# A change to a kernel

A Trainium2 kernel in raw Bass. Each change is traced through the code before it is run; then its result is given, and at the end why.

## The inputs

From the reference program:

~~~python
kernel_name = 'mk_gnn_resnorm_d2_gnn_r32_d7b6f4'
~~~

The reference program's inputs, by name, type and shape:

~~~text
x: float32 [3125, 64]
src: int32 [100000]
dst: int32 [100000]
edge_attr_16: float32 [100000, 16]
L0_gnn_W_att: float32 [64, 16]
L0_gnn_W_i: float32 [64, 64]
L0_gnn_b_i: float32 [64]
L0_gnn_W_j: float32 [64, 64]
L0_gnn_b_j: float32 [64]
L0_gnn_W_v: float32 [64, 64]
L0_gnn_b_v: float32 [64]
L0_gnn_res_dense_W: float32 [3, 64, 64]
L0_gnn_res_dense_b: float32 [3, 64]
L0_gnn_res_res_W: float32 [3, 64, 64]
L0_gnn_res_res_b: float32 [3, 64]
L0_gnn_gate: float32 [64]
L1_gnn_l1_wq: float32 [64, 128]
L1_gnn_l1_bq: float32 [128]
L1_gnn_l1_wk: float32 [64, 128]
L1_gnn_l1_bk: float32 [128]
L1_gnn_l1_wv: float32 [64, 128]
L1_gnn_l1_bv: float32 [128]
L1_gnn_l1_ws: float32 [64, 64]
L1_gnn_l1_bs: float32 [64]
L1_gnn_l2_wq: float32 [64, 128]
L1_gnn_l2_bq: float32 [128]
L1_gnn_l2_wk: float32 [64, 128]
L1_gnn_l2_bk: float32 [128]
L1_gnn_l2_wv: float32 [64, 128]
L1_gnn_l2_bv: float32 [128]
L1_gnn_l2_ws: float32 [64, 64]
L1_gnn_l2_bs: float32 [64]
~~~

## The kernel

This version passes the check below. Parts that the changes do not touch are left out, as marked.

~~~python
from contextlib import ExitStack
import concourse.bass as bass
from concourse import mybir
N = 3125
E = 100000
F = 64
R = 16
P = 125
NT = N // P
EJ = E // P
G = 8
NG = EJ // G
HALF = (NT + 1) // 2
HC = HALF * P
LC = HC // 5
BLK = 2
D = BLK * P
NC = -(-NT // BLK)
ND = NC * D
QC = ND // 10
FILLS = 20
FILL = -(-(N * ND + P) // (128 * FILLS))
RING = 5
BANKS = 6
LAG = 5
LOG_LAG = 3
ACCS = G
BIG = 1e30
FLOOR = -1e20
HEADS = 2
EXP_LN_SET = 6
VW = F + 1
ATT = NC * NT
def build(nc, x, src, dst, edge_attr, W_att, W_i, b_i, W_j, b_j, W_v, b_v, rd_W, rd_b, rr_W, rr_b, gate,
# ... lines 35 to 37 left out
    i32 = mybir.dt.int32
    ALU = mybir.AluOpType
    ACT = mybir.ActivationFunctionType
    AX = mybir.AxisListType.X
    layers = [(wq1, bq1, wk1, bk1, wv1, bv1, ws1, bs1), (wq2, bq2, wk2, bk2, wv2, bv2, ws2, bs2)]
    xj_dram = nc.dram_tensor("xj_rows", [N, F], f32, kind="Internal").ap()
    acc_dram = [nc.dram_tensor(f"message_sums{u}", [N + P, F], f32, kind="Internal").ap() for u in range(ACCS)]
    cnt_dram = nc.dram_tensor("edge_counts", [128 * FILLS * FILL, 1], f32, kind="Internal").ap()
    cnt_fills = cnt_dram.rearrange("(p a b) o -> p a (b o)", p=128, a=FILLS)
    cnt_rows = cnt_dram[0:N * ND, :].rearrange("(t p d) o -> p t (d o)", p=P, t=NT)
    log_dram = nc.dram_tensor("log_counts", [NT, P, ND], f32, kind="Internal").ap()
    ctx = ExitStack()
    with ctx:
        ctx.enter_context(nc.allow_non_contiguous_dma(reason="short bias columns"))
        def sb(name, cols, dt=f32):
            return ctx.enter_context(nc.sbuf_tensor(name, [128, cols], dt))
        sems = {}
        def sem(name):
            if name not in sems:
                sems[name] = ctx.enter_context(nc.semaphore(name))
            return sems[name]
        T = sb("scores", 2 * NT * HEADS * D)
# ... lines 60 to 70 left out
        CL = sb("counts_and_logs", 2 * RING * D)
        qct = sb("q_chunk", HEADS * D)
        WL = sb("layer_weights", 2 * (128 + 128 + 192))
        BC = sb("bias_columns", 12)
        ident = sb("identity", 128)
        identh = sb("identity16", 128, f16)
        small = sb("small", 192)
        halfc = sb("half_column", 1)
        kh = sb("keys16", 2 * G, f16)
        PS = ctx.enter_context(nc.psum_tensor("PS", [128, 8, 512], f32))
        def grid(t, a, off=0, b=None, parts=128):
            return t[0:parts, off:off + a * b].rearrange("p (a b) -> p a b", b=b)
        X = Xt[0:P, :].rearrange("p (j h f) -> p j h f", h=2, f=F)
        X1 = grid(X1t, NT, 0, F, P)
        H = grid(Ht, NT, 0, F, P)
        SK = grid(SKt, NT, 0, F, P)
        BD = grid(SKt, 9, 0, 128)
        BDraw = grid(T, 9, 0, 128)
        xT2 = O1t[:, 0:HC]
        M = kTt[:, 0:HC]
        Z = qTt[:, 0:HC]
        LG = Vt[:, 0:HC]
        XA = hTt[:, 0:HC]
        XJ = T[:, 1200:1200 + HC]
        XJn = grid(T, NT + 1, 3000, F, P)
        zero_tile = T[0:P, 5000:5000 + 26 * F]
        cfill = T[:, 21000:21000 + FILL]
        at = [7000]
        def take(n):
            at[0] += n
            return at[0] - n
        o = take(EJ)
        src_i = T[0:P, o:o + EJ].bitcast(i32)
        o = take(EJ)
        dst_i = T[0:P, o:o + EJ].bitcast(i32)
        SelS = grid(T, G, take(G * P), P, P)
        SelD = grid(T, G, take(G * P), P, P)
        SelP = grid(T, G, take(G * P), P, P)
        tmpP = grid(T, G, take(G * P), P, P)
        tmpS = grid(T, G, take(G * P), P, P)
        gx = [T[0:P, o:o + G * F] for o in (take(G * F), take(G * F))]
        msg = grid(T, G, take(G * F), F, P)
        cm = [T[0:P, o:o + G * F] for o in (take(G * F), take(G * F))]
        f8 = [T[0:P, o:o + G * R] for o in (take(G * R), take(G * R))]
        o = take(P)
        fT = T[:, o:o + P]
        o = take(G * F)
        Wblk = T[:, o:o + G * F]
        o = take(P)
        low = T[0:P, o:o + P]
        o = take(R)
        Watt = T[0:F, o:o + R]
        o = take(F)
        WattT = T[0:R, o:o + F]
        assert at[0] <= 21000
        sc = [0]
        def col(n, parts=P):
            sc[0] += n
            assert sc[0] <= 160
            return small[0:parts, sc[0] - n:sc[0]]
        srcf, dstf, tS, tC, base, sumC, preS, preP = (col(G) for _ in range(8))
        dcur = [col(G).bitcast(i32) for _ in range(2)]
        sidx = [col(G).bitcast(i32) for _ in range(2)]
        cidx = [col(G).bitcast(i32) for _ in range(2)]
        cnt = [col(G) for _ in range(2)]
        trash_i = col(2).bitcast(i32)
        trash = col(2)
        srch, dsth = kh[0:P, 0:G], kh[0:P, G:2 * G]
        ACC = [grid(T, NT, u * NT * F, F, P) for u in range(ACCS)]
        AGG = X
        Tt = T[0:P, :].rearrange("p (b i h d) -> p b i h d", b=2, i=NT, h=HEADS)
        RM = Rt[0:P, :].rearrange("p (h d) -> p h d", h=HEADS)
        MB = MBt[0:P, :].rearrange("p (h d) -> p h d", h=HEADS)
# ... lines 144 to 147 left out
        V = Vt[0:P, :].rearrange("p (t h c) -> p t h c", t=NT, h=HEADS)
        AO = [hTt[0:VW, :], O1t[0:VW, :]]
# ... lines 150 to 156 left out
        def wq_(l):
            return WL[:, l * 448:l * 448 + 128]
        def wk_(l):
            return WL[:, l * 448 + 128:l * 448 + 256]
        def wv_(l):
            return WL[:, l * 448 + 256:l * 448 + 448]
# ... lines 163 to 167 left out
        def qk_bank(n):
            return PS[:, n % BANKS, 0:QC]
        def product(stage, a):
            return PS[:, (5 * stage + a) % 8, 0:LC]
        def cols(v, a):
            return v[:, a * LC:(a + 1) * LC]
        def five(v):
            return v.rearrange("p (a b) -> p a b", a=5)
        fe = edge_attr.rearrange("(p j) r -> p (j r)", p=P)
        block = ctx.enter_context(nc.Block())
        @block.sync
        def _(sp):
# ... lines 180 to 191 left out
                for i, b in ((4, rd_b), (7, rr_b)):
                    sp.dma_start(BC[q, i:i + 3], b.rearrange("k f -> f k")).then_inc(sem("weights_loaded"), 16)
            sp.dma_start(Watt, W_att).then_inc(sem("watt_loaded"), 16)
            sp.dma_start(src_i, src.rearrange("(p j) -> p j", p=P)).then_inc(sem("edges_loaded"), 16)
            sp.dma_start(dst_i, dst.rearrange("(p j) -> p j", p=P)).then_inc(sem("edges_loaded"), 16)
            sp.wait_ge(sem("fills_set"), 2)
            for u in range(ACCS):
                sp.dma_start(acc_dram[u].rearrange("(p t) f -> p (t f)", p=P), zero_tile).then_inc(sem("sums_cleared"), 16)
            for a in range(3, FILLS):
                if a == 5:
                    sp.wait_ge(sem("xj_stored"), 16)
                    for u in range(2):
                        sp.wait_ge(sem(f"f_loaded{u}"), 16)
                sp.dma_start(cnt_fills[:, a, :], cfill).then_inc(sem("counts_cleared"), 16)
            sp.wait_ge(sem("weights_cleared"), 1)
            for l, (wq, bq, wk, bk, wv, bv, ws, bs) in enumerate(layers):
                for w, b, dest in ((wq, bq, wq_(l)), (wk, bk, wk_(l)), (wv, bv, wv_(l)[:, 0:128]), (ws, bs, wv_(l)[:, 128:192])):
                    sp.dma_start(dest[0:F, :], w).then_inc(sem("layer_weights"), 16)
                    sp.dma_start(dest[F:F + 1, :], b.rearrange("(o f) -> o f", o=1)).then_inc(sem("layer_weights"), 16)
            def load_f(g, u):
                sp.wait_ge(sem("fT_in_psum"), g - 1)
                sp.dma_start(f8[u], fe[:, bass.ds(g * (G * R), G * R)]).then_inc(sem(f"f_loaded{u}"), 16)
            with sp.Fori(1, NG // 2) as k:
                for u in range(2):
                    load_f(2 * k + u, u)
            for u in range(ACCS):
                sp.wait_ge(sem(f"sum_added{u}"), 16 * NG)
                sp.dma_start(ACC[u], acc_dram[u][0:N, :].rearrange("(t p) f -> p t f", p=P)).then_inc(sem(f"sums_loaded{u}"), 16)
            sp.wait_ge(sem("count_added"), 16 * EJ)
            for l in range(2):
                if l:
                    for r in range(RING):
                        sp.wait_ge(sem(f"log_stored{r}"), 16 * ATT // RING)
                def settled():
                    sp.sem_inc(sem("sync_waited"), 1)
                def load(c, i):
                    n = l * ATT + c * NT + i
                    r = i % RING
                    if not (isinstance(n, int) and n < RING):
                        sp.wait_ge(sem("scored"), n - RING + 1)
                        settled()
                        if l == 0:
                            sp.wait_ge(sem(f"log_stored{r}"), 16 * (NT // RING) * c + 16 * (i // RING))
                        settled()
                    src_rows = log_dram.rearrange("t p d -> p t d") if l else cnt_rows
                    sp.dma_start(Cb[r], src_rows[:, i, bass.ds(c * D, D)]).then_inc(sem(f"count_loaded{r}"), 16)
                def store(c, i):
                    n = l * ATT + c * NT + i
                    sp.wait_ge(sem("masked"), n + 1)
                    settled()
                    sp.dma_start(log_dram[i, :, bass.ds(c * D, D)], Cb[i % RING]).then_inc(sem(f"log_stored{i % RING}"), 16)
                def chunk(c):
                    for i in range(NT + 3):
                        if i < NT:
                            load(c, i)
                        if l == 0 and i >= 3:
                            store(c, i - 3)
# ... lines 249 to 255 left out
        def _(pool):
            nc.gpsimd.memset(BDraw, 0.0).then_inc(sem("bd_zeroed"), 1)
            nc.gpsimd.memset(ident[:, :], 0.0).then_inc(sem("ident_zeroed"), 1)
            pool.wait_ge(sem("ident_zeroed"), 1)
            nc.gpsimd.affine_select(out=ident[:, :], in_=ident[:, :], compare_op=ALU.not_equal, fill=1.0, base=0,
                                    pattern=[[-1, 128]], channel_multiplier=1).then_inc(sem("ident_ready"), 1)
            nc.gpsimd.memset(zero_tile, 0.0).then_inc(sem("fills_set"), 1)
            nc.gpsimd.memset(cfill, -0.5).then_inc(sem("fills_set"), 1)
            nc.gpsimd.memset(WL[:, :], 0.0).then_inc(sem("weights_cleared"), 1)
            nc.gpsimd.memset(Wblk, 0.0).then_inc(sem("wblk_zeroed"), 1)
            nc.gpsimd.memset(low, 1.0).then_inc(sem("low_set"), 1)
            pool.wait_ge(sem("low_set"), 1)
            nc.gpsimd.affine_select(out=low, in_=low, compare_op=ALU.is_gt, fill=0.0, base=0,
                                    pattern=[[-1, P]], channel_multiplier=1).then_inc(sem("low_ready"), 1)
            nc.gpsimd.iota(trash_i[:, 0:1], pattern=[[0, 1]], base=N, channel_multiplier=1).then_inc(sem("trash_iota"), 1)
            nc.gpsimd.iota(trash_i[:, 1:2], pattern=[[0, 1]], base=N * ND, channel_multiplier=1).then_inc(sem("trash_iota"), 1)
            def settled():
                pool.sem_inc(sem("pool_waited"), 1)
            def gather(g, u, s):
                pool.indirect_dma_start(gx[u][:, s * F:(s + 1) * F], None, xj_dram,
                                        bass.IndirectOffsetOnAxis(ap=dcur[u][:, s:s + 1], axis=0)
                                        ).then_inc(sem(f"gathered{u}"), 16)
            def scatter(g, u, s):
                pool.wait_ge(sem(f"sum_added{s}"), 16 * g)
                settled()
                pool.indirect_dma_start(acc_dram[s], bass.IndirectOffsetOnAxis(ap=sidx[u][:, s:s + 1], axis=0),
                                        cm[u][:, s * F:(s + 1) * F], None, compute_op=ALU.add
                                        ).then_inc(sem(f"sum_added{s}"), 16)
                pool.wait_ge(sem("count_added"), 16 * G * g + 16 * s)
                settled()
                pool.indirect_dma_start(cnt_dram, bass.IndirectOffsetOnAxis(ap=cidx[u][:, s:s + 1], axis=0),
                                        cnt[u][:, s:s + 1], None, compute_op=ALU.add
                                        ).then_inc(sem("count_added"), 16)
            def group(g, u, gathers, scatters):
                if gathers:
                    pool.wait_ge(sem("targets_staged"), g + 1)
                if scatters:
                    pool.wait_ge(sem("combined"), g - 1)
                    pool.wait_ge(sem("indexed"), g - 1)
                settled()
                for s in range(G):
                    if gathers:
                        gather(g, u, s)
                    if scatters:
                        scatter(g - 2, u, s)
            pool.wait_ge(sem("xj_stored"), 16)
            for u in range(2):
                group(u, u, True, False)
            pool.wait_ge(sem("sums_cleared"), 16 * ACCS)
            pool.wait_ge(sem("counts_cleared"), 16 * FILLS)
            for u in range(2):
                group(2 + u, u, True, True)
# ... lines 308 to 312 left out
            for l in range(2):
                if l == 0:
                    pool.wait_ge(sem("y_ready"), 5)
                    nc.gpsimd.memset(hTt[F:128, :], 0.0).then_inc(sem("hT_zeroed"), 1)
                    pool.wait_ge(sem("hT_zeroed"), 1)
                else:
                    pool.wait_ge(sem("att_block"), 9 * l)
                nc.gpsimd.memset(hTt[F:F + 1, :], 1.0).then_inc(sem("hT_cleared"), 1)
                def shift(c, b, i):
                    if i == 0:
                        pool.wait_ge(sem("max_spread"), l * NC + c + 1)
                    nc.gpsimd.tensor_tensor(Tt[:, b, i], Tt[:, b, i], MB, ALU.subtract).then_inc(sem("shifted"), 1)
# ... lines 325 to 331 left out
        def _(act):
            ssp_n, lin_n = [0], [0]
            def load_exp_ln():
                act.add_instruction(mybir.InstLoadActFuncSet(name=nc.get_next_instruction_name(), engine=mybir.EngineType.Activation, act_func_set_id=EXP_LN_SET, ins=[], outs=[]))
# ... lines 336 to 339 left out
            def ssp(z):
                k = ssp_n[0]
                ssp_n[0] += 1
                act.wait_ge(sem("ssp_done"), k)
                nc.scalar.activation(LG, z, ACT.Abs).then_inc(sem("ssp_abs"), 1)
                act.wait_ge(sem("ssp_abs"), k + 1)
                nc.scalar.activation(LG, LG, ACT.Exp, scale=-1.0).then_inc(sem("ssp_exp"), 1)
                act.wait_ge(sem("ssp_exp"), k + 1)
                nc.scalar.activation(LG, LG, ACT.Ln, scale=0.5, bias=halfc[:, :]).then_inc(sem("ssp_ln"), 1)
            def lin_bias(b):
                lin_n[0] += 1
                act.wait_ge(sem("lin_done"), lin_n[0])
                act.wait_ge(sem("ssp_done"), ssp_n[0])
                nc.scalar.activation(five(Z), lin5, ACT.Identity, bias=BC[:, b:b + 1]).then_inc(sem("lin_used"), 1)
                act.wait_ge(sem("lin_used"), lin_n[0])
# ... lines 355 to 363 left out
            act.wait_ge(sem("watt_in_psum"), 1)
            nc.scalar.activation(WattT, PS[0:R, 7, 0:F], ACT.Copy).then_inc(sem("wattT_copied"), 1)
            lin_bias(1)
            ssp(Z)
            act.wait_ge(sem("xj_in_psum"), 1)
            for h in range(2):
                nc.scalar.activation(XJn[:, HALF * h:HALF * h + 12, :].rearrange("p (a b) f -> p a b f", a=3),
                                     PS[0:P, 0:3, :].rearrange("p a (b h f) -> p a b h f", h=2, f=F)[:, :, :, h, :],
                                     ACT.Copy).then_inc(sem("xj_part"), 1)
                nc.scalar.activation(XJn[:, HALF * h + 12, :], PS[0:P, 3, F * h:F * h + F], ACT.Copy).then_inc(sem("xj_part"), 1)
            act.wait_ge(sem("xj_part"), 4)
            act.dma_start(xj_dram.rearrange("(t p) f -> p t f", p=P), XJn[:, 0:NT, :]).then_inc(sem("xj_stored"), 16)
            act.wait_ge(sem("wblk_zeroed"), 1)
            act.wait_ge(sem("wattT_copied"), 1)
            for j in range(G):
                act.dma_start(Wblk[R * j:R * j + R, F * j:F * j + F], WattT).then_inc(sem("wblk_ready"), 16)
            for u in range(2):
                act.dma_start(f8[u], fe[:, u * G * R:(u + 1) * G * R]).then_inc(sem(f"f_loaded{u}"), 16)
            lin_bias(0)
            ssp(Z)
            def edge_group(g, u, first):
                act.wait_ge(sem("fT_in_psum"), g + 1)
                act.wait_ge(sem("g_in_psum"), g)
                nc.scalar.activation(fT, PS[:, 4, 0:P], ACT.Copy).then_inc(sem("fT_copied"), 1)
                act.wait_ge(sem("comb_in_psum"), g + 1)
                if not first:
                    for s in range(ACCS):
                        act.wait_ge(sem(f"sum_added{s}"), 16 * (g - 1))
                nc.scalar.activation(cm[u], PS[0:P, 6, :], ACT.Copy).then_inc(sem("combined"), 1)
            for u in range(2):
                edge_group(u, u, True)
            with act.Fori(1, NG // 2) as k:
# ... lines 396 to 416 left out
            def ln_act(k):
                act.wait_ge(sem("ln_centered"), k + 1)
                nc.scalar.activation(lnsq, H, ACT.Square).then_inc(sem("ln_squared"), 1)
                act.wait_ge(sem("ln_var"), k + 1)
                nc.scalar.activation(lnvar, lnvar, ACT.Sqrt).then_inc(sem("ln_std"), 1)
# ... lines 422 to 433 left out
                def values(b):
                    n = min(2, NT - 2 * b)
                    act.wait_ge(sem("v_in_psum"), 13 * l + b + 1)
                    pv = PS[0:P, 6 + b % 2, 0:n * 192].rearrange("p (t c) -> p t c", t=n)
                    for h in range(HEADS):
                        nc.scalar.activation(V[:, 2 * b:2 * b + n, h, 0:F], pv[:, :, F * h:F * h + F], ACT.Copy).then_inc(sem("v_copied"), 1)
                    nc.scalar.activation(SK[:, 2 * b:2 * b + n, :], pv[:, :, 128:192], ACT.Copy).then_inc(sem("v_copied"), 1)
                def logs(c, i):
                    n = c * NT + i
                    act.wait_ge(sem(f"count_loaded{i % RING}"), 16 * (NT // RING) * c + 16 * (i // RING + 1))
                    if not (isinstance(n, int) and n < RING):
                        act.wait_ge(sem("masked"), n - RING + 1)
                    nc.scalar.activation(Lb[i % RING], Cb[i % RING], ACT.Abs).then_inc(sem("magnitude"), 1)
                    act.wait_ge(sem("magnitude"), n + 1)
                    nc.scalar.activation(Lb[i % RING], Lb[i % RING], ACT.Ln, bias=halfc[0:P, :]).then_inc(sem("logged"), 1)
                def exps(c, b, i):
                    if isinstance(c, int) and c == NC - 1:
                        if i % 2:
                            act.wait_ge(sem("shifted_by_vector"), l * (NT // 2) + i // 2 + 1)
                        else:
                            act.wait_ge(sem("shifted"), (l + 1) * (ATT - NT // 2) - HALF + i // 2 + 1)
                    else:
                        act.wait_ge(sem("shifted"), l * (ATT - NT // 2) + c * NT + i + 1)
                    nc.scalar.activation(Tt[:, b, i], Tt[:, b, i], ACT.Exp).then_inc(sem("weighed"), 1)
                def copy_q(c):
                    if not (isinstance(c, int) and l == 0 and c == 0):
                        act.wait_ge(sem("scores_in_psum"), l * ATT + c * NT)
                    for h in range(HEADS):
                        nc.scalar.activation(qc[F * h:F * h + F, h * D:h * D + D], qT[F * h:F * h + F, bass.ds(c * D, D)], ACT.Copy
                                             ).then_inc(sem("qc_ready"), 1)
                def stage(c, b, first, last):
                    if not last and l == 0:
                        for i in range(LOG_LAG):
                            logs(c, i)
                    if not first:
                        act.wait_ge(sem("max_in_psum"), l * NC + c)
                        nc.scalar.activation(MB, PS[0:P, 7, 0:HEADS * D].rearrange("p (h d) -> p h d", h=HEADS), ACT.Copy).then_inc(sem("max_spread"), 1)
                    for i in range(NT):
                        if not first:
                            exps(c - 1, 1 - b, i)
                        if not last and l == 0 and i + LOG_LAG < NT:
                            logs(c, i + LOG_LAG)
                        if first and i % 2 == 0:
                            values(i // 2)
                    if not last and not (isinstance(c, int) and c == NC - 1):
                        copy_q(c + 1)
                    if not first:
                        act.wait_ge(sem("weighted_sums"), l * ATT + c * NT)
                        for h in range(HEADS):
                            nc.scalar.activation(AO[h][:, bass.ds((c - 1) * D, D)], PS[0:VW, 6, h * D:(h + 1) * D], ACT.Copy
                                                 ).then_inc(sem("attended"), 1)
# ... lines 485 to 503 left out
        def _(dve):
            ssp_n, lin_n = [0], [0]
            def ssp(z, dest):
                ssp_n[0] += 1
                dve.wait_ge(sem("ssp_ln"), ssp_n[0])
                nc.vector.scalar_tensor_tensor(dest, z, 0.0, LG, ALU.max, ALU.add).then_inc(sem("ssp_done"), 1)
            chain = [0]
            def link(ins):
                chain[0] += 1
                ins.then_inc(sem("vector_chain"), 1)
                dve.wait_ge(sem("vector_chain"), chain[0])
            nc.vector.memset(qc, 0.0).then_inc(sem("qc_zeroed"), 1)
            nc.vector.memset(halfc[:, :], 0.5).then_inc(sem("half_set"), 1)
            nc.vector.memset(X[:, HALF - 1, 1, :], 0.0).then_inc(sem("pad_zeroed"), 1)
            dve.wait_ge(sem("ident_ready"), 1)
            nc.vector.tensor_copy(identh[:, :], ident[:, :]).then_inc(sem("ident16_ready"), 1)
            dve.wait_ge(sem("trash_iota"), 2)
            nc.vector.tensor_copy(trash, trash_i).then_inc(sem("trash_ready"), 1)
            dve.wait_ge(sem("trash_ready"), 1)
            dve.wait_ge(sem("edges_loaded"), 32)
            def stage_targets(g, u):
                nc.vector.tensor_copy(dcur[u], dst_i[:, bass.ds(g * G, G)]).then_inc(sem("targets_staged"), 1)
            def stage(g):
                sl = bass.ds(g * G, G)
                nc.vector.tensor_copy(srcf, src_i[:, sl]).then_inc(sem("keys_copied"), 1)
                nc.vector.tensor_copy(dstf, dst_i[:, sl]).then_inc(sem("keys_copied"), 1)
                nc.vector.tensor_scalar(srch, src_i[:, sl], float(-(N // 2)), None, ALU.add).then_inc(sem("keys_copied"), 1)
                nc.vector.tensor_scalar(dsth, dst_i[:, sl], float(-(N // 2)), None, ALU.add).then_inc(sem("keys_copied"), 1)
                dve.wait_ge(sem("keys_copied"), 4 * g + 4)
                dve.sem_inc(sem("staged"), 1)
            def compute(g, u, k, first, last):
# ... lines 535 to 538 left out
                for b in range(2):
                    q = slice(4 * b, 4 * b + 4)
                    for key, sel, bank in ((srch, SelS, b), (dsth, SelD, 2 + b)):
                        nc.vector.tensor_tensor(sel[:, q, :], PS[0:P, bank, 0:4 * P].rearrange("p (a b) -> p a b", a=4),
                                                key[:, q].unsqueeze(2).to_broadcast([P, 4, P]), ALU.is_equal
                                                ).then_inc(sem("matched"), 1)
                dve.wait_ge(sem("matched"), 4 * g + 4)
                nc.vector.tensor_tensor(SelP, SelS, SelD, ALU.mult).then_inc(sem("pairs"), 1)
                lowb = low.unsqueeze(1).to_broadcast([P, G, P])
                nc.vector.tensor_tensor(tmpS, SelS, lowb, ALU.mult).then_inc(sem("before_s"), 1)
                dve.wait_ge(sem("pairs"), g + 1)
                nc.vector.tensor_tensor(tmpP, SelP, lowb, ALU.mult).then_inc(sem("before_p"), 1)
                if not first:
                    dve.wait_ge(sem("count_added"), 16 * G * (g - 1))
                    for s in range(ACCS):
                        dve.wait_ge(sem(f"sum_added{s}"), 16 * (g - 1))
                nc.vector.tensor_reduce(cnt[u], SelP, AX, ALU.add).then_inc(sem("counted"), 1)
                dve.wait_ge(sem("before_s"), g + 1)
                nc.vector.tensor_reduce(preS, tmpS, AX, ALU.add).then_inc(sem("earlier"), 1)
                dve.wait_ge(sem("before_p"), g + 1)
                nc.vector.tensor_reduce(preP, tmpP, AX, ALU.add).then_inc(sem("earlier"), 1)
                nc.vector.scalar_tensor_tensor(base, srcf, float(ND), dstf, ALU.mult, ALU.add).then_inc(sem("cells"), 1)
                nc.vector.tensor_scalar(tS, srcf, -1.0, trash[:, 0:1], ALU.mult, ALU.add).then_inc(sem("to_trash"), 1)
                dve.wait_ge(sem("cells"), g + 1)
                nc.vector.tensor_scalar(tC, base, -1.0, trash[:, 1:2], ALU.mult, ALU.add).then_inc(sem("to_trash"), 1)
                dve.wait_ge(sem("to_trash"), 2 * g + 2)
                dve.wait_ge(sem("earlier"), 2 * g + 2)
                nc.vector.scalar_tensor_tensor(tS, preS, 0.0, tS, ALU.is_gt, ALU.mult).then_inc(sem("moved"), 1)
                nc.vector.scalar_tensor_tensor(tC, preP, 0.0, tC, ALU.is_gt, ALU.mult).then_inc(sem("moved"), 1)
                dve.wait_ge(sem("moved"), 2 * g + 2)
                nc.vector.tensor_tensor(sidx[u], tS, srcf, ALU.add).then_inc(sem("index_parts"), 1)
                nc.vector.tensor_tensor(cidx[u], tC, base, ALU.add).then_inc(sem("index_parts"), 1)
                dve.wait_ge(sem("counted"), g + 1)
                dve.wait_ge(sem("index_parts"), 2 * g + 2)
                dve.sem_inc(sem("indexed"), 1)
                if not last:
                    stage(g + 1)
                dve.wait_ge(sem(f"gathered{u}"), 16 * G * (k + 1))
                dve.wait_ge(sem("g_in_psum"), g + 1)
                nc.vector.tensor_tensor(msg.rearrange("p a b -> p (a b)"), gx[u], PS[0:P, 5, :], ALU.mult).then_inc(sem("messages"), 1)
            stage_targets(0, 0)
            stage(0)
            ssp(xT2, XA)
            ssp(Z, XJ)
            ssp(Z, M)
            dve.wait_ge(sem("low_ready"), 1)
            for u in range(2):
                compute(u, u, 0, True, False)
# ... lines 587 to 630 left out
            def layernorm(k, dest):
                link(nc.vector.tensor_reduce(lnsum, H, AX, ALU.add))
                link(nc.vector.tensor_scalar(lnsum, lnsum, 1.0 / F, None, ALU.mult))
                nc.vector.tensor_tensor(H, H, lnsum.unsqueeze(2).to_broadcast([P, NT, F]), ALU.subtract).then_inc(sem("ln_centered"), 1)
                dve.wait_ge(sem("ln_squared"), k + 1)
                link(nc.vector.tensor_reduce(lnvar, lnsq, AX, ALU.add))
                nc.vector.tensor_scalar(lnvar, lnvar, 1.0 / F, 1e-5, ALU.mult, ALU.add).then_inc(sem("ln_var"), 1)
                dve.wait_ge(sem("ln_std"), k + 1)
                link(nc.vector.reciprocal(lnvar, lnvar))
                return nc.vector.tensor_tensor(dest, H, lnvar.unsqueeze(2).to_broadcast([P, NT, F]), ALU.mult)
# ... lines 641 to 650 left out
                def log_mask(c, i):
                    dve.wait_ge(sem("logged"), c * NT + i + 1)
                    nc.vector.scalar_tensor_tensor(Cb[i % RING], Cb[i % RING], BIG, Lb[i % RING], ALU.mult, ALU.min
                                                   ).then_inc(sem("masked"), 1)
                def score(c, b, i):
                    n = l * ATT + c * NT + i
                    if l == 0:
                        dve.wait_ge(sem("masked"), n + 1)
                    else:
                        dve.wait_ge(sem(f"count_loaded{i % RING}"), 16 * (NT // RING) * c + 16 * (l * ATT // RING + i // RING + 1))
                    dve.wait_ge(sem("scores_in_psum"), n + 1)
                    nc.vector.tensor_tensor(Tt[:, b, i], score_ring[i % BANKS].rearrange("p (h d) -> p h d", h=HEADS),
                                            Cb[i % RING].unsqueeze(1).to_broadcast([P, HEADS, D]), ALU.add).then_inc(sem("scored"), 1)
                def running(c, b, i):
                    n = l * ATT + c * NT + i
                    dve.wait_ge(sem("scored"), n + 1)
                    if i == 0:
                        nc.vector.tensor_copy(RM, Tt[:, b, 0]).then_inc(sem("max_run"), 1)
                    else:
                        dve.wait_ge(sem("max_run"), n)
                        nc.vector.tensor_tensor(RM, RM, Tt[:, b, i], ALU.max).then_inc(sem("max_run"), 1)
                def column_max(c):
                    dve.wait_ge(sem("max_moved"), l * NC + c + 1)
                    nc.vector.tensor_reduce(mrow, PS[0:P, 7, 0:HEADS * D].rearrange("p (a b) -> p a b", b=P), AX, ALU.max
                                            ).then_inc(sem("max_reduced"), 1)
                    dve.wait_ge(sem("max_reduced"), l * NC + c + 1)
                    nc.vector.tensor_scalar(mrow, mrow, FLOOR, None, ALU.max).then_inc(sem("max_ready"), 1)
                def stage_att(c, b, first):
                    for i in range(NT + 2):
                        if i < NT and l == 0:
                            log_mask(c, i)
                        if i == 0 and not first:
                            column_max(c - 1)
                        if i >= 2:
                            score(c, b, i - 2)
                            running(c, b, i - 2)
# ... lines 687 to 709 left out
        def _(pe):
            lin_n = [0]
            def lin(w, v):
                pe.wait_ge(sem("lin_used"), lin_n[0])
                lin_n[0] += 1
                for a in range(5):
                    ins = nc.tensor.matmul(PS[:, a, 0:LC], BD[:, w, :], v[:, a * LC:(a + 1) * LC], start=True, stop=True)
                ins.then_inc(sem("lin_done"), 1)
            pe.wait_ge(sem("ident_ready"), 1)
            pe.wait_ge(sem("x_loaded"), 32)
            pe.wait_ge(sem("pad_zeroed"), 1)
            def to_features(a, name):
                for j in range(HALF):
                    ins = nc.tensor.transpose(block_at[j], a[:, j, :, :].rearrange("p h f -> p (h f)"), ident[0:P, 0:P])
                ins.then_inc(sem(name), 1)
            def to_nodes(a, name):
                for j in range(HALF):
                    ins = nc.tensor.transpose(node_at[j], a[:, j * P:(j + 1) * P], ident[:, :])
                ins.then_inc(sem(name), 1)
# ... lines 729 to 745 left out
            def edge_group(g, u, k):
                pe.wait_ge(sem("staged"), g + 1)
                pe.wait_ge(sem("matched"), 4 * g)
                for key, bank in ((srch, 0), (dsth, 2)):
                    for s in range(G):
                        ins = nc.tensor.matmul(PS[0:P, bank + s // 4, (s % 4) * P:(s % 4 + 1) * P],
                                               key[:, s:s + 1].to_broadcast([P, P]), identh[0:P, 0:P], start=True, stop=True)
                ins.then_inc(sem("keys_in_psum"), 1)
                pe.wait_ge(sem(f"f_loaded{u}"), 16 * (k + 1))
                pe.wait_ge(sem("fT_copied"), g)
                nc.tensor.transpose(PS[:, 4, 0:P], f8[u], ident[0:P, 0:P]).then_inc(sem("fT_in_psum"), 1)
                pe.wait_ge(sem("fT_copied"), g + 1)
                pe.wait_ge(sem("messages"), g)
                nc.tensor.matmul(PS[0:P, 5, :], fT, Wblk, start=True, stop=True).then_inc(sem("g_in_psum"), 1)
                pe.wait_ge(sem("matched"), 4 * g + 4)
                pe.wait_ge(sem("messages"), g + 1)
                pe.wait_ge(sem("combined"), g)
                for s in range(G):
                    ins = nc.tensor.matmul(PS[0:P, 6, s * F:(s + 1) * F], SelS[:, s, :], msg[:, s, :], start=True, stop=True)
                ins.then_inc(sem("comb_in_psum"), 1)
            pe.wait_ge(sem("wblk_ready"), 16 * G)
            for u in range(2):
# ... lines 768 to 774 left out
            for k in range(3):
                for a in range(5):
                    if k:
                        pe.wait_ge(sem("residual_added"), 5 * (k - 1) + a + 1)
                    nc.tensor.matmul(product(2 * k, a), BD[:, 3 + k, :], cols(M, a), start=True, stop=True).then_inc(sem("product_done"), 1)
                for a in range(5):
                    pe.wait_ge(sem("block_ssp"), 5 * k + a + 1)
# ... lines 782 to 805 left out
                def values(b):
                    v = 13 * l + b
                    if b >= 2:
                        pe.wait_ge(sem("v_copied"), 3 * (v - 1))
                    for t in range(2 * b, min(2 * b + 2, NT)):
                        ins = nc.tensor.matmul(PS[0:P, 6 + b % 2, t % 2 * 192:(t % 2 + 1) * 192], hT[:, t * P:(t + 1) * P], wv_(l),
                                               start=True, stop=True)
                    ins.then_inc(sem("v_in_psum"), 1)
                def scores(c, i):
                    n = l * ATT + c * NT + i
                    if not (isinstance(n, int) and n < BANKS):
                        pe.wait_ge(sem("scored"), n if i == 0 else n - BANKS + 1)
                    nc.tensor.matmul(score_ring[i % BANKS], kT[:, i * P:(i + 1) * P], qc, start=True, stop=True
                                     ).then_inc(sem("scores_in_psum"), 1)
                def weighted(c, b, i):
                    n = l * ATT + c * NT + i
                    pe.wait_ge(sem("weighed"), n + 1)
                    if i == 0:
                        pe.wait_ge(sem("attended"), 2 * (l * NC + c + 1))
                    for h in range(HEADS):
                        ins = nc.tensor.matmul(PS[0:VW, 6, h * D:(h + 1) * D], V[:, i, h, :], Tt[:, b, i, h, :],
                                               start=i == 0 and h == 0, stop=i == NT - 1, skip_group_check=True)
                    ins.then_inc(sem("weighted_sums"), 1)
                def move_max(c):
                    pe.wait_ge(sem("max_run"), l * ATT + (c + 1) * NT)
                    for q in range(BLK * HEADS):
                        ins = nc.tensor.transpose(PS[0:P, 7, q * P:(q + 1) * P], Rt[0:P, q * P:(q + 1) * P], ident[0:P, 0:P])
                    ins.then_inc(sem("max_moved"), 1)
                def spread_max(c):
                    pe.wait_ge(sem("max_ready"), l * NC + c + 1)
                    for q in range(BLK * HEADS):
                        ins = nc.tensor.matmul(PS[0:P, 7, q * P:(q + 1) * P], mrow[:, q:q + 1].to_broadcast([P, P]),
                                               ident[0:P, 0:P], start=True, stop=True)
                    ins.then_inc(sem("max_in_psum"), 1)
# ... lines 840 to 873 left out
_INS = ['x', 'src', 'dst', 'edge_attr_16', 'L0_gnn_W_att', 'L0_gnn_W_i', 'L0_gnn_b_i', 'L0_gnn_W_j', 'L0_gnn_b_j', 'L0_gnn_W_v', 'L0_gnn_b_v', 'L0_gnn_res_dense_W', 'L0_gnn_res_dense_b', 'L0_gnn_res_res_W', 'L0_gnn_res_res_b', 'L0_gnn_gate', 'L1_gnn_l1_wq', 'L1_gnn_l1_bq', 'L1_gnn_l1_wk', 'L1_gnn_l1_bk', 'L1_gnn_l1_wv', 'L1_gnn_l1_bv', 'L1_gnn_l1_ws', 'L1_gnn_l1_bs', 'L1_gnn_l2_wq', 'L1_gnn_l2_bq', 'L1_gnn_l2_wk', 'L1_gnn_l2_bk', 'L1_gnn_l2_wv', 'L1_gnn_l2_bv', 'L1_gnn_l2_ws', 'L1_gnn_l2_bs']
_OUTS = [((3125, 64), 'float32')]
def kernel(**inputs):
# ... lines 877 to 882 left out
    for name in _INS:
        a = _np.ascontiguousarray(inputs[name])
        arrays[f"in_{name}_dram"] = a
        args.append(nc.dram_tensor(f"in_{name}_dram", a.shape, _mybir.dt.from_np(a.dtype), kind="ExternalInput").ap())
    for i, (shape, dtype) in enumerate(_OUTS):
        dt = _mybir.dt.from_np(_np.dtype(dtype))
        args.append(nc.dram_tensor(f"out_{i}_dram", shape, dt, kind="ExternalOutput").ap())
# ... lines 890 to 893 left out
~~~

## The check

Each version is built for the chip and then run in the instruction-level simulator with its race detector on. The run must end, and the outputs must be finite and agree with the reference within bounds. A version can fail by a data race, a semaphore race, a deadlock, NaN or inf, wrong values, a read of memory that it has not written, or a refusal by the build. The simulator fills memory that was never written with NaN and refuses most reads of bytes that still belong to an earlier tile.

## Change 1, to the kernel above

~~~diff
--- before.py
+++ after.py
@@ -7,9 +7,13 @@
 R = 16
 P = 125
 NT = N // P
-EJ = E // P
 G = 8
+EP = 128
+EJ = -(-E // (EP * 2 * G)) * 2 * G
 NG = EJ // G
+LASTP = E - (EP - 1) * EJ
+LASTG = LASTP // G
+assert 0 < LASTP and LASTP % (2 * G) == 0 and 2 * LASTG >= NG
 HALF = (NT + 1) // 2
 HC = HALF * P
 LC = HC // 5
@@ -19,12 +23,13 @@
 ND = NC * D
 QC = ND // 10
 FILLS = 20
-FILL = -(-(N * ND + P) // (128 * FILLS))
+FILL = -(-(N * ND + EP) // (128 * FILLS))
 RING = 5
 BANKS = 6
 LAG = 5
 LOG_LAG = 3
-ACCS = G
+ACCS = 4
+TURNS = G // ACCS
 BIG = 1e30
 FLOOR = -1e20
 HEADS = 2
@@ -41,7 +46,7 @@
     AX = mybir.AxisListType.X
     layers = [(wq1, bq1, wk1, bk1, wv1, bv1, ws1, bs1), (wq2, bq2, wk2, bk2, wv2, bv2, ws2, bs2)]
     xj_dram = nc.dram_tensor("xj_rows", [N, F], f32, kind="Internal").ap()
-    acc_dram = [nc.dram_tensor(f"message_sums{u}", [N + P, F], f32, kind="Internal").ap() for u in range(ACCS)]
+    acc_dram = [nc.dram_tensor(f"message_sums{u}", [N + EP, F], f32, kind="Internal").ap() for u in range(ACCS)]
     cnt_dram = nc.dram_tensor("edge_counts", [128 * FILLS * FILL, 1], f32, kind="Internal").ap()
     cnt_fills = cnt_dram.rearrange("(p a b) o -> p a (b o)", p=128, a=FILLS)
     cnt_rows = cnt_dram[0:N * ND, :].rearrange("(t p d) o -> p t (d o)", p=P, t=NT)
@@ -100,34 +105,34 @@
             at[0] += n
             return at[0] - n
         o = take(EJ)
-        src_i = T[0:P, o:o + EJ].bitcast(i32)
-        o = take(EJ)
-        dst_i = T[0:P, o:o + EJ].bitcast(i32)
-        SelS = grid(T, G, take(G * P), P, P)
-        SelD = grid(T, G, take(G * P), P, P)
-        SelP = grid(T, G, take(G * P), P, P)
-        tmpP = grid(T, G, take(G * P), P, P)
-        tmpS = grid(T, G, take(G * P), P, P)
-        gx = [T[0:P, o:o + G * F] for o in (take(G * F), take(G * F))]
-        msg = grid(T, G, take(G * F), F, P)
-        cm = [T[0:P, o:o + G * F] for o in (take(G * F), take(G * F))]
-        f8 = [T[0:P, o:o + G * R] for o in (take(G * R), take(G * R))]
-        o = take(P)
-        fT = T[:, o:o + P]
+        src_i = T[:, o:o + EJ].bitcast(i32)
+        dst_o = o = take(EJ)
+        dst_i = T[:, o:o + EJ].bitcast(i32)
+        SelS = grid(T, G, take(G * EP), EP)
+        SelD = grid(T, G, take(G * EP), EP)
+        SelP = grid(T, G, take(G * EP), EP)
+        tmpP = grid(T, G, take(G * EP), EP)
+        tmpS = grid(T, G, take(G * EP), EP)
+        gx = [T[:, o:o + G * F] for o in (take(G * F), take(G * F))]
+        msg = grid(T, G, take(G * F), F)
+        cm = [T[:, o:o + G * F] for o in (take(G * F), take(G * F))]
+        f8 = [T[:, o:o + G * R] for o in (take(G * R), take(G * R))]
+        o = take(EP)
+        fT = T[:, o:o + EP]
         o = take(G * F)
         Wblk = T[:, o:o + G * F]
-        o = take(P)
-        low = T[0:P, o:o + P]
+        o = take(EP)
+        low = T[:, o:o + EP]
         o = take(R)
         Watt = T[0:F, o:o + R]
         o = take(F)
         WattT = T[0:R, o:o + F]
         assert at[0] <= 21000
         sc = [0]
-        def col(n, parts=P):
+        def col(n):
             sc[0] += n
             assert sc[0] <= 160
-            return small[0:parts, sc[0] - n:sc[0]]
+            return small[:, sc[0] - n:sc[0]]
         srcf, dstf, tS, tC, base, sumC, preS, preP = (col(G) for _ in range(8))
         dcur = [col(G).bitcast(i32) for _ in range(2)]
         sidx = [col(G).bitcast(i32) for _ in range(2)]
@@ -135,7 +140,7 @@
         cnt = [col(G) for _ in range(2)]
         trash_i = col(2).bitcast(i32)
         trash = col(2)
-        srch, dsth = kh[0:P, 0:G], kh[0:P, G:2 * G]
+        srch, dsth = kh[:, 0:G], kh[:, G:2 * G]
         ACC = [grid(T, NT, u * NT * F, F, P) for u in range(ACCS)]
         AGG = X
         Tt = T[0:P, :].rearrange("p (b i h d) -> p b i h d", b=2, i=NT, h=HEADS)
@@ -173,7 +178,12 @@
             return v[:, a * LC:(a + 1) * LC]
         def five(v):
             return v.rearrange("p (a b) -> p a b", a=5)
-        fe = edge_attr.rearrange("(p j) r -> p (j r)", p=P)
+        def edge_parts(a):
+            return [(slice(0, EP - 1), a[0:(EP - 1) * EJ]), (slice(EP - 1, EP), a[(EP - 1) * EJ:E])]
+        def load_features(eng, g, u, last):
+            for (q, rows), first in zip(edge_parts(edge_attr), (g, g - LASTG if last else g)):
+                v = rows.rearrange("(p j) r -> p (j r)", p=q.stop - q.start)
+                eng.dma_start(f8[u][q, :], v[:, bass.ds(first * (G * R), G * R)]).then_inc(sem(f"f_loaded{u}"), 16)
         block = ctx.enter_context(nc.Block())
         @block.sync
         def _(sp):
@@ -192,30 +202,35 @@
                 for i, b in ((4, rd_b), (7, rr_b)):
                     sp.dma_start(BC[q, i:i + 3], b.rearrange("k f -> f k")).then_inc(sem("weights_loaded"), 16)
             sp.dma_start(Watt, W_att).then_inc(sem("watt_loaded"), 16)
-            sp.dma_start(src_i, src.rearrange("(p j) -> p j", p=P)).then_inc(sem("edges_loaded"), 16)
-            sp.dma_start(dst_i, dst.rearrange("(p j) -> p j", p=P)).then_inc(sem("edges_loaded"), 16)
+            sp.wait_ge(sem("edges_padded"), 2)
+            for a, dest in ((src, src_i), (dst, dst_i)):
+                for q, keys in edge_parts(a):
+                    sp.dma_start(dest[q, 0:EJ if q.start == 0 else LASTP], keys.rearrange("(p j) -> p j", p=q.stop - q.start)
+                                 ).then_inc(sem("edges_loaded"), 16)
             sp.wait_ge(sem("fills_set"), 2)
             for u in range(ACCS):
-                sp.dma_start(acc_dram[u].rearrange("(p t) f -> p (t f)", p=P), zero_tile).then_inc(sem("sums_cleared"), 16)
+                sp.dma_start(acc_dram[u][0:N + P, :].rearrange("(p t) f -> p (t f)", p=P), zero_tile).then_inc(sem("sums_cleared"), 16)
+                sp.dma_start(acc_dram[u][N + P:N + EP, :], zero_tile[0:EP - P, 0:F]).then_inc(sem("sums_cleared"), 16)
             for a in range(3, FILLS):
                 if a == 5:
                     sp.wait_ge(sem("xj_stored"), 16)
                     for u in range(2):
-                        sp.wait_ge(sem(f"f_loaded{u}"), 16)
+                        sp.wait_ge(sem(f"f_loaded{u}"), 32)
                 sp.dma_start(cnt_fills[:, a, :], cfill).then_inc(sem("counts_cleared"), 16)
             sp.wait_ge(sem("weights_cleared"), 1)
             for l, (wq, bq, wk, bk, wv, bv, ws, bs) in enumerate(layers):
                 for w, b, dest in ((wq, bq, wq_(l)), (wk, bk, wk_(l)), (wv, bv, wv_(l)[:, 0:128]), (ws, bs, wv_(l)[:, 128:192])):
                     sp.dma_start(dest[0:F, :], w).then_inc(sem("layer_weights"), 16)
                     sp.dma_start(dest[F:F + 1, :], b.rearrange("(o f) -> o f", o=1)).then_inc(sem("layer_weights"), 16)
-            def load_f(g, u):
+            def load_f(g, u, last):
                 sp.wait_ge(sem("fT_in_psum"), g - 1)
-                sp.dma_start(f8[u], fe[:, bass.ds(g * (G * R), G * R)]).then_inc(sem(f"f_loaded{u}"), 16)
-            with sp.Fori(1, NG // 2) as k:
-                for u in range(2):
-                    load_f(2 * k + u, u)
+                load_features(sp, g, u, last)
+            for first, end, last in ((1, LASTG // 2, False), (LASTG // 2, NG // 2, True)):
+                with sp.Fori(first, end) as k:
+                    for u in range(2):
+                        load_f(2 * k + u, u, last)
             for u in range(ACCS):
-                sp.wait_ge(sem(f"sum_added{u}"), 16 * NG)
+                sp.wait_ge(sem(f"sum_added{u}"), 16 * TURNS * NG)
                 sp.dma_start(ACC[u], acc_dram[u][0:N, :].rearrange("(t p) f -> p t f", p=P)).then_inc(sem(f"sums_loaded{u}"), 16)
             sp.wait_ge(sem("count_added"), 16 * EJ)
             for l in range(2):
@@ -259,6 +274,8 @@
             pool.wait_ge(sem("ident_zeroed"), 1)
             nc.gpsimd.affine_select(out=ident[:, :], in_=ident[:, :], compare_op=ALU.not_equal, fill=1.0, base=0,
                                     pattern=[[-1, 128]], channel_multiplier=1).then_inc(sem("ident_ready"), 1)
+            nc.gpsimd.iota(src_i[:, LASTP:EJ], pattern=[[0, EJ - LASTP]], base=N, channel_multiplier=0).then_inc(sem("edges_padded"), 1)
+            nc.gpsimd.memset(T[:, dst_o + LASTP:dst_o + EJ], 0.0).then_inc(sem("edges_padded"), 1)
             nc.gpsimd.memset(zero_tile, 0.0).then_inc(sem("fills_set"), 1)
             nc.gpsimd.memset(cfill, -0.5).then_inc(sem("fills_set"), 1)
             nc.gpsimd.memset(WL[:, :], 0.0).then_inc(sem("weights_cleared"), 1)
@@ -266,7 +283,7 @@
             nc.gpsimd.memset(low, 1.0).then_inc(sem("low_set"), 1)
             pool.wait_ge(sem("low_set"), 1)
             nc.gpsimd.affine_select(out=low, in_=low, compare_op=ALU.is_gt, fill=0.0, base=0,
-                                    pattern=[[-1, P]], channel_multiplier=1).then_inc(sem("low_ready"), 1)
+                                    pattern=[[-1, EP]], channel_multiplier=1).then_inc(sem("low_ready"), 1)
             nc.gpsimd.iota(trash_i[:, 0:1], pattern=[[0, 1]], base=N, channel_multiplier=1).then_inc(sem("trash_iota"), 1)
             nc.gpsimd.iota(trash_i[:, 1:2], pattern=[[0, 1]], base=N * ND, channel_multiplier=1).then_inc(sem("trash_iota"), 1)
             def settled():
@@ -276,11 +293,12 @@
                                         bass.IndirectOffsetOnAxis(ap=dcur[u][:, s:s + 1], axis=0)
                                         ).then_inc(sem(f"gathered{u}"), 16)
             def scatter(g, u, s):
-                pool.wait_ge(sem(f"sum_added{s}"), 16 * g)
+                a = s % ACCS
+                pool.wait_ge(sem(f"sum_added{a}"), 16 * (TURNS * g + s // ACCS))
                 settled()
-                pool.indirect_dma_start(acc_dram[s], bass.IndirectOffsetOnAxis(ap=sidx[u][:, s:s + 1], axis=0),
+                pool.indirect_dma_start(acc_dram[a], bass.IndirectOffsetOnAxis(ap=sidx[u][:, s:s + 1], axis=0),
                                         cm[u][:, s * F:(s + 1) * F], None, compute_op=ALU.add
-                                        ).then_inc(sem(f"sum_added{s}"), 16)
+                                        ).then_inc(sem(f"sum_added{a}"), 16)
                 pool.wait_ge(sem("count_added"), 16 * G * g + 16 * s)
                 settled()
                 pool.indirect_dma_start(cnt_dram, bass.IndirectOffsetOnAxis(ap=cidx[u][:, s:s + 1], axis=0),
@@ -301,7 +319,7 @@
             pool.wait_ge(sem("xj_stored"), 16)
             for u in range(2):
                 group(u, u, True, False)
-            pool.wait_ge(sem("sums_cleared"), 16 * ACCS)
+            pool.wait_ge(sem("sums_cleared"), 32 * ACCS)
             pool.wait_ge(sem("counts_cleared"), 16 * FILLS)
             for u in range(2):
                 group(2 + u, u, True, True)
@@ -378,18 +396,18 @@
             for j in range(G):
                 act.dma_start(Wblk[R * j:R * j + R, F * j:F * j + F], WattT).then_inc(sem("wblk_ready"), 16)
             for u in range(2):
-                act.dma_start(f8[u], fe[:, u * G * R:(u + 1) * G * R]).then_inc(sem(f"f_loaded{u}"), 16)
+                load_features(act, u, u, False)
             lin_bias(0)
             ssp(Z)
             def edge_group(g, u, first):
                 act.wait_ge(sem("fT_in_psum"), g + 1)
                 act.wait_ge(sem("g_in_psum"), g)
-                nc.scalar.activation(fT, PS[:, 4, 0:P], ACT.Copy).then_inc(sem("fT_copied"), 1)
+                nc.scalar.activation(fT, PS[:, 4, 0:EP], ACT.Copy).then_inc(sem("fT_copied"), 1)
                 act.wait_ge(sem("comb_in_psum"), g + 1)
                 if not first:
-                    for s in range(ACCS):
-                        act.wait_ge(sem(f"sum_added{s}"), 16 * (g - 1))
-                nc.scalar.activation(cm[u], PS[0:P, 6, :], ACT.Copy).then_inc(sem("combined"), 1)
+                    for a in range(ACCS):
+                        act.wait_ge(sem(f"sum_added{a}"), 16 * TURNS * (g - 1))
+                nc.scalar.activation(cm[u], PS[:, 6, :], ACT.Copy).then_inc(sem("combined"), 1)
             for u in range(2):
                 edge_group(u, u, True)
             with act.Fori(1, NG // 2) as k:
@@ -520,7 +538,7 @@
             dve.wait_ge(sem("trash_iota"), 2)
             nc.vector.tensor_copy(trash, trash_i).then_inc(sem("trash_ready"), 1)
             dve.wait_ge(sem("trash_ready"), 1)
-            dve.wait_ge(sem("edges_loaded"), 32)
+            dve.wait_ge(sem("edges_loaded"), 64)
             def stage_targets(g, u):
                 nc.vector.tensor_copy(dcur[u], dst_i[:, bass.ds(g * G, G)]).then_inc(sem("targets_staged"), 1)
             def stage(g):
@@ -539,19 +557,19 @@
                 for b in range(2):
                     q = slice(4 * b, 4 * b + 4)
                     for key, sel, bank in ((srch, SelS, b), (dsth, SelD, 2 + b)):
-                        nc.vector.tensor_tensor(sel[:, q, :], PS[0:P, bank, 0:4 * P].rearrange("p (a b) -> p a b", a=4),
-                                                key[:, q].unsqueeze(2).to_broadcast([P, 4, P]), ALU.is_equal
+                        nc.vector.tensor_tensor(sel[:, q, :], PS[:, bank, 0:4 * EP].rearrange("p (a b) -> p a b", a=4),
+                                                key[:, q].unsqueeze(2).to_broadcast([EP, 4, EP]), ALU.is_equal
                                                 ).then_inc(sem("matched"), 1)
                 dve.wait_ge(sem("matched"), 4 * g + 4)
                 nc.vector.tensor_tensor(SelP, SelS, SelD, ALU.mult).then_inc(sem("pairs"), 1)
-                lowb = low.unsqueeze(1).to_broadcast([P, G, P])
+                lowb = low.unsqueeze(1).to_broadcast([EP, G, EP])
                 nc.vector.tensor_tensor(tmpS, SelS, lowb, ALU.mult).then_inc(sem("before_s"), 1)
                 dve.wait_ge(sem("pairs"), g + 1)
                 nc.vector.tensor_tensor(tmpP, SelP, lowb, ALU.mult).then_inc(sem("before_p"), 1)
                 if not first:
                     dve.wait_ge(sem("count_added"), 16 * G * (g - 1))
-                    for s in range(ACCS):
-                        dve.wait_ge(sem(f"sum_added{s}"), 16 * (g - 1))
+                    for a in range(ACCS):
+                        dve.wait_ge(sem(f"sum_added{a}"), 16 * TURNS * (g - 1))
                 nc.vector.tensor_reduce(cnt[u], SelP, AX, ALU.add).then_inc(sem("counted"), 1)
                 dve.wait_ge(sem("before_s"), g + 1)
                 nc.vector.tensor_reduce(preS, tmpS, AX, ALU.add).then_inc(sem("earlier"), 1)
@@ -575,7 +593,7 @@
                     stage(g + 1)
                 dve.wait_ge(sem(f"gathered{u}"), 16 * G * (k + 1))
                 dve.wait_ge(sem("g_in_psum"), g + 1)
-                nc.vector.tensor_tensor(msg.rearrange("p a b -> p (a b)"), gx[u], PS[0:P, 5, :], ALU.mult).then_inc(sem("messages"), 1)
+                nc.vector.tensor_tensor(msg.rearrange("p a b -> p (a b)"), gx[u], PS[:, 5, :], ALU.mult).then_inc(sem("messages"), 1)
             stage_targets(0, 0)
             stage(0)
             ssp(xT2, XA)
@@ -748,20 +766,20 @@
                 pe.wait_ge(sem("matched"), 4 * g)
                 for key, bank in ((srch, 0), (dsth, 2)):
                     for s in range(G):
-                        ins = nc.tensor.matmul(PS[0:P, bank + s // 4, (s % 4) * P:(s % 4 + 1) * P],
-                                               key[:, s:s + 1].to_broadcast([P, P]), identh[0:P, 0:P], start=True, stop=True)
+                        ins = nc.tensor.matmul(PS[:, bank + s // 4, (s % 4) * EP:(s % 4 + 1) * EP],
+                                               key[:, s:s + 1].to_broadcast([EP, EP]), identh[:, :], start=True, stop=True)
                 ins.then_inc(sem("keys_in_psum"), 1)
-                pe.wait_ge(sem(f"f_loaded{u}"), 16 * (k + 1))
+                pe.wait_ge(sem(f"f_loaded{u}"), 32 * (k + 1))
                 pe.wait_ge(sem("fT_copied"), g)
-                nc.tensor.transpose(PS[:, 4, 0:P], f8[u], ident[0:P, 0:P]).then_inc(sem("fT_in_psum"), 1)
+                nc.tensor.transpose(PS[:, 4, 0:EP], f8[u], ident[:, :]).then_inc(sem("fT_in_psum"), 1)
                 pe.wait_ge(sem("fT_copied"), g + 1)
                 pe.wait_ge(sem("messages"), g)
-                nc.tensor.matmul(PS[0:P, 5, :], fT, Wblk, start=True, stop=True).then_inc(sem("g_in_psum"), 1)
+                nc.tensor.matmul(PS[:, 5, :], fT, Wblk, start=True, stop=True).then_inc(sem("g_in_psum"), 1)
                 pe.wait_ge(sem("matched"), 4 * g + 4)
                 pe.wait_ge(sem("messages"), g + 1)
                 pe.wait_ge(sem("combined"), g)
                 for s in range(G):
-                    ins = nc.tensor.matmul(PS[0:P, 6, s * F:(s + 1) * F], SelS[:, s, :], msg[:, s, :], start=True, stop=True)
+                    ins = nc.tensor.matmul(PS[:, 6, s * F:(s + 1) * F], SelS[:, s, :], msg[:, s, :], start=True, stop=True)
                 ins.then_inc(sem("comb_in_psum"), 1)
             pe.wait_ge(sem("wblk_ready"), 16 * G)
             for u in range(2):
~~~

### Trace

1. Hunks in order.
 - Constants: EP = 128, EJ rounded up, LASTP, LASTG, FILL with EP, ACCS 8 to 4, TURNS = 2.
 - `message_sums` grow to N + EP rows.
 - The T carving and `small`/`kh` columns go to 128 partitions; `col` loses `parts`.
 - `fe` is replaced by `edge_parts` and `load_features`.
 - Sync: waits on `edges_padded`, four key loads, an extra clear per accumulator, `f_loaded` at 32, split feature loop, `sum_added` times TURNS.
 - Pool: pad iota and memset, `low` at 128, scatter on `s % ACCS`, `sums_cleared` at 32 * ACCS.
 - Act: feature loads, `fT` and `cm` at 128 wide, `sum_added` waits.
 - Vector: `edges_loaded` 64, 128-wide compares, `sum_added` waits, `msg`.
 - Tensor: 128-wide key matmuls, transpose, products.

2. Constants. 100000 / 2048 = 48.83, so EJ = 49 * 16 = 784 and NG = 98. LASTP = 100000 - 127 * 784 = 432, which is 27 * 16. LASTG = 54, and 108 >= 98. The asserts hold. D = 250, NC = 13, ND = 3250 and N * ND = 10156250. FILL = ceil(10156378 / 2560) = 3968, which is the old value. `cfill` ends at 24968 of 25000.

3. Carving of T. From 7000: 1568 keys, 5 * 1024 selections, 1024 gx, 512 msg, 1024 cm, 256 f8, 128 fT, 512 Wblk, 128 low, 16 and 64. The sum is 10352, so the end is 17352, under the assert of 21000. The `small` columns used in print are 64 + 64 + 4 = 132 of 160.

4. Key loads. Is every byte of the 128 x 784 keys written before it is read? Pool writes columns 432 to 783 of all partitions: `src_i` gets N by `iota` with step 0 and `channel_multiplier=0`, and `dst_i` gets 0.0, whose bits are integer 0. Sync then runs `sp.wait_ge(sem("edges_padded"), 2)` before DMAs to rows 0..126, columns 0..783, and to row 127, columns 0..431. Both writers overlap in rows 0..126, and the wait orders them. Vector waits for `edges_loaded` 64, which is four DMAs of 16. The pads of row 127 reach it through the same chain. Nothing in pool before the pads waits on sync in the printed lines, so no cycle arises.

5. Pad edges. Could row 127 of groups 54..97 corrupt a real sum? Its src is 3125 and its half-precision key is 3125 - 1562 = 1563, while real keys end at 1562; integers up to 2048 are exact in that format. So no other row matches: SelS[127, s, :] has only its own 1. `preS` is 0 and `sidx` = 3125, row N. The trash row of partition p is N + p, and partition 0 never has an earlier match, so row N collides with nobody in one scatter. The Trainium skill's DMA page warns that a repeated destination in one accumulating scatter loses additions; here indices stay unique. `cidx` = 3125 * 3250 + 0 = N * ND, exact below 2^24, and outside `cnt_dram[0:N * ND, :]`. The largest trash indices are 3125 + 127 = 3252 in 3253 rows, and 10156377 in 128 * 20 * 3968 = 10158080. The gather takes row 0 of `xj_rows`, in bounds and finite.

6. Features. `rows` of the first part is 99568 x 16, viewed as 127 x 12544 = 98 * 128. The last part is 1 x 6912 = 54 * 128. The first loop has k = 1..26, so g = 2..53, and row 127 reads up to 53 * 128 + 128 = 6912. The second has k = 27..48, so g = 54..97, and row 127 reads groups 0..43. All in bounds; the re-read features are finite and go only to the trash row.

7. `f_loaded{u}`. Each load is two DMAs, 32. At g = 0 PE waits 32, at g = 2 it waits 64 and at g = 97, with k = 48, 1568. Can a later load fill an earlier count? Load g waits `fT_in_psum` at g - 1, meaning the transpose of g - 2 is done, and that transpose came after its own full 32 * k. The prologue loads from act are separated from sync's loads by the wait for 32 at `a == 5`. So at most one pair per semaphore is outstanding, and the full count needs both. The same wait protects `f8[u]` from being overwritten while read.

8. Clears. `acc_dram[u][0:N + P, :]` is 3250 rows = 125 * 26, equal to `zero_tile`. The three extra rows come from `zero_tile[0:3, 0:64]`, set before `fills_set`. Eight DMAs give 128, and pool waits 32 * 4 = 128.

9. Scatter turns. For g = 0: s = 0 waits `sum_added0` at 0, s = 4 waits at 16. For g = 1, s = 0 waits 32. For g = 97, s = 7 on accumulator 3 waits 16 * 195 = 3120 and ends at 3136. Sync waits 16 * 2 * 98 = 3136. Each wait equals everything issued on that semaphore, so the read-modify-writes into one accumulator never overlap. Does this self-wait stall? Only earlier DMAs of the same queue are awaited, so it finishes.

10. Reuse of `cm[u]`, `sidx[u]` and `cnt[u]`. At group g act waits `16 * TURNS * (g - 1)`; after scatters 0..g-2 each accumulator holds 2 * (g - 1) increments. For g = 2 that is 32, both turns of group 0. Vector has the same waits plus `16 * G * (g - 1)` for counts. Neither can be met early, as pool adds at most one outstanding increment per accumulator.

11. Width on TensorE. Four key rows take 4 * 128 * 4 = 2048 bytes, exactly one PSUM bank, and s // 4 keeps each output inside a bank. Every key matmul starts and stops alone, so the bit clearing that the Trainium skill's PSUM page describes for a starting matmul disturbs no partial sum. lhsT is 128 x 128 by broadcast, rhs `identh[:, :]` is fully copied from `ident`. The transpose of 128 x 128 `f8[u]` into bank 4 matches `fT`. Banks 5 and 6 hold 512 columns as before. PE still waits `matched` at 4 * g before overwriting banks 0..3.

12. Width on Vector. `sel[:, q, :]` is 128 x 4 x 128, the PSUM view agrees, and the key broadcast is `[EP, 4, EP]`. One PSUM input only. `low` is memset and selected on 128 x 128; `trash` is filled on 128 rows by the full-height iota. No row 125..127 operand is read unwritten in print.

13. Accumulator loads. `ACC[0..3]` cover T 0..6400, clear of the edge tiles at 7000 and up. The old XJ, XJn and zero tile there are read before the scatters begin, through `xj_stored` and `sums_cleared`. The later overwriting of T by scores follows the counts, loaded after `count_added` at 16 * 784, which pool reaches with 98 * 8 scatters.

14. Unseen lines. The Vector sum over `ACC`, the Pool, Vector and TensorE loops over NG and any other user of `col` or `fe` are left out; nothing printed passes `parts` or still names `fe`. The verdict rests on the rest.

15. Weighing. No race, starvation, index or shape fault follows from the printed lines. The riskiest new access is the padded row 127, and `iota(src_i[:, LASTP:EJ], ... base=N` together with the unused trash row N closes it. The halved accumulators are closed by `16 * (TURNS * g + s // ACCS)`. The forecast is a pass, with the remaining doubt in the unseen summation.

Verdict before the run: it passes the check (chance of passing: 87 in 100).

### Result

The version passed the check.

## Why change 1 passed

A near version failed with a data race:

~~~text
RaceCondition: Serialization hazard (Pool instruction with Q7 core 6 writing SBUF partitions 96-111 then Pool instruction with Q7 core 0 writing SBUF partitions 96-111): the earlier instruction is Pool instruction #8 and engine Pool is only synchronized with Pool instructions through #6 when the current instruction issues; two Q7 cores both reading, or both writing, the same 16 SBUF partitions at the same time can corrupt data and hang the Pool engine (seen on trn2 hardware). Make the Pool engine wait for the earlier instruction's completion before it issues the current one.
Earlier instruction:
[cut]
~~~

From that version to this one (the hunks that bear on the fault; 5 others are left out):

~~~diff
--- before.py
+++ after.py
@@ -274,6 +275,6 @@
             nc.gpsimd.affine_select(out=ident[:, :], in_=ident[:, :], compare_op=ALU.not_equal, fill=1.0, base=0,
                                     pattern=[[-1, 128]], channel_multiplier=1).then_inc(sem("ident_ready"), 1)
-            nc.gpsimd.iota(src_i[96:128, LASTP:EJ], pattern=[[0, EJ - LASTP]], base=N, channel_multiplier=0).then_inc(sem("edges_padded"), 1)
-            nc.gpsimd.memset(T[96:128, dst_o + LASTP:dst_o + EJ], 0.0).then_inc(sem("edges_padded"), 1)
+            nc.gpsimd.iota(src_i[:, LASTP:EJ], pattern=[[0, EJ - LASTP]], base=N, channel_multiplier=0).then_inc(sem("edges_padded"), 1)
+            nc.gpsimd.memset(T[:, dst_o + LASTP:dst_o + EJ], 0.0).then_inc(sem("edges_padded"), 1)
             nc.gpsimd.memset(zero_tile, 0.0).then_inc(sem("fills_set"), 1)
             nc.gpsimd.memset(cfill, -0.5).then_inc(sem("fills_set"), 1)
~~~

The easiest place to break was the pair of pad writes queued straight after the `ident` `affine_select`, with no Pool wait between.

The GPSIMD page says consecutive Pool instructions do not synchronize the Q7 cores. The rule that decides comes from the message: two cores both reading, or both writing, the same 16 partitions at once are a hazard, seen on trn2. Cores are counted from the operand's start partition.

In the near version `src_i[96:128, LASTP:EJ]` started at 96, so core 0 served 96–111. A full-height instruction starting at 0 uses core 6 for them. The message gives exactly this: core 6 writing 96–111, then core 0, with Pool synchronized only through #6 while the earlier one is #8. The pair is likely the `affine_select` and the pad `iota`; the details are cut. `pool.wait_ge(sem("ident_zeroed"), 1)` covers the memsets before the select, not the select itself.

The passing lines write `src_i[:, LASTP:EJ]` and `T[:, dst_o + LASTP:dst_o + EJ]`. Both start at 0, so core 6 keeps 96–111 throughout that sequence. Writing all 128 rows is harmless: sync waits for `edges_padded` at 2 before the real keys land. No run on a chip is shown.

The trace in hindsight. The forecast was right, but without the decisive reason. Step 4 reached the right lines, "Pool writes columns 432 to 783 of all partitions", and closed them against the DMAs only; it never compared these writes with the neighbouring Pool instructions core by core. Step 15 credits the pads with the unused trash row, a value argument, so the real risk stayed unexamined.

The recounts agree: carving ends at 17352, row 127 reads up to 6912, `f_loaded` ends at 1568, `sum_added` at 3136.

Step 14 rests on left-out lines, the sum over `ACC` and the other loops; the pass settles that doubt for the simulator.

To carry over. When a change adds a Pool compute instruction beside others with no wait between, compare the operands' start partitions: a start at 96 next to a full-height operand that starts at 0 puts two Q7 cores on the same 16 partitions.
